# A change to a kernel

A Trainium2 kernel in raw Bass. Each change is traced through the code before it is run; then its result is given, and at the end why.

## The inputs

The reference program's inputs, by name, type and shape:

~~~text
x: float32 [16, 128, 256]
ctx_1024: float32 [16, 128, 256]
L0_attn_Wqkv: float32 [768, 256]
L0_attn_bqkv: float32 [768]
L0_attn_gq: float32 [256]
L0_attn_gk: float32 [256]
L0_attn_Wout: float32 [256, 256]
L0_attn_bout: float32 [256]
L0_attn_gout: float32 [256]
L0_xattn_Wq: float32 [256, 256]
L0_xattn_Wk: float32 [256, 256]
L0_xattn_Wv: float32 [256, 256]
L0_xattn_Wproj: float32 [256, 256]
L0_ffn_attention_mask: float32 [4, 1, 1024, 1024]
L0_ffn_position_ids: int32 [4, 1024]
L0_ffn_router_w: float32 [256, 1]
L0_ffn_router_b: float32 [1]
L0_ffn_wq: float32 [256, 256]
L0_ffn_wk: float32 [256, 256]
L0_ffn_wv: float32 [256, 256]
L0_ffn_wo: float32 [256, 256]
L0_ffn_w1: float32 [256, 1024]
L0_ffn_w2: float32 [1024, 256]
L0_ffn_ln1: float32 [256]
L0_ffn_ln2: float32 [256]
L1_attn_w_qkv: float32 [256, 768]
L1_attn_b_qkv: float32 [768]
L1_attn_w_proj: float32 [256, 256]
L1_attn_b_proj: float32 [256]
L1_xattn_Wq: float32 [256, 256]
L1_xattn_Wk: float32 [256, 256]
L1_xattn_Wv: float32 [256, 256]
L1_xattn_Wo: float32 [256, 256]
L1_xattn_bo: float32 [256]
L1_ffn_router_w: float32 [16, 256]
L1_ffn_bias: float32 [16]
L1_ffn_gate_w: float32 [16, 256, 256]
L1_ffn_up_w: float32 [16, 256, 256]
L1_ffn_down_w: float32 [16, 256, 256]
L1_ffn_sh_gate_w: float32 [256, 512]
L1_ffn_sh_up_w: float32 [256, 512]
L1_ffn_sh_down_w: float32 [512, 256]
~~~

## The kernel

This version passes the check below. Parts that the changes do not touch are left out, as marked.

~~~python
from contextlib import ExitStack
import numpy as np
import concourse.bass as bass
from concourse import mybir
from concourse.alu_op_type import AluOpType as ALU
F32 = mybir.dt.float32
F32R = mybir.dt.float32r
BF16 = mybir.dt.bfloat16
I32 = mybir.dt.int32
ACT = mybir.ActivationFunctionType
AX = mybir.AxisListType
P = 128
B = 16
D = 256
KC = D // P
H = 16
HD = D // H
# ... lines 18 to 20 left out
SCALE = HD ** -0.5
# ... lines 22 to 25 left out
TSEQ = 8
# ... lines 27 to 30 left out
XW = D + 2
# ... lines 32 to 45 left out
NEG = -1e30
# ... lines 47 to 50 left out
def layout(*fields):
    at, where = 0, {}
    for name, width in fields:
        where[name] = slice(at, at + width)
        at += width
    return where, at
# ... lines 57 to 59 left out
ROWS, N_ROWS = layout(("bqkv", 3 * D), ("gq", D), ("gk", D), ("bout", D), ("gout", D), ("ln1", D),
                      ("ln2", D), ("bv", D), ("bproj", D), ("bo", D), ("router_b", 1), ("ebias", E))
COLS, N_COLS = layout(("bqk", 2 * KC), ("router_w", KC))
def constants():
# ... lines 64 to 67 left out
    c[:, CONST["causal"]] = np.where(j <= p, 0.0, NEG)
# ... lines 69 to 85 left out
class Turn:
    def __init__(self, b, p, half):
        self.b, self.p, self.half = b, p, half
        self.peeled = isinstance(b, int)
def turn(b):
    return Turn(b, b % 2, b // 2)
class Step:
    def __init__(self, sem, n, round=0, turns=B):
        self.sem, self.n, self.round, self.turns = sem, n, round, turns
    def again(self, round):
        return Step(self.sem, self.n, round, self.turns)
    def at(self, t, k, back=0):
        return self.n * (t.b + self.turns * self.round - back) + k
    def end(self):
        return self.n * self.turns * (self.round + 1)
def wait(eng, step, t, k, back=0):
    if t.peeled and t.b + step.turns * step.round < back:
        return
    eng.wait_ge(step.sem, step.at(t, k, back))
def wait_end(eng, step):
    eng.wait_ge(step.sem, step.end())
def pipelined(eng, stages, start=0, stop=B, peel=0):
    deepest = max(lag for _, lag in stages)
    first = start + max(deepest + deepest % 2 + 2, peel)
    def iteration(i):
        for stage, lag in stages:
            if start <= i - lag < stop:
                stage(turn(i - lag))
    for i in range(start, first):
        iteration(i)
    with eng.Fori(first // 2, stop // 2) as j:
        for u in (0, 1):
            for stage, lag in stages:
                b = u - lag
                stage(Turn(2 * j + b, b % 2, j + b // 2))
    for i in range(stop, stop + deepest):
        iteration(i)
def chained(eng, rounds):
    deepest = max(lag for _, lag in rounds[0])
    first = deepest + deepest % 2 + 2
    def iteration(i):
        for k, (_, lag) in enumerate(rounds[0]):
            b = i - lag
            if 0 <= b < B * len(rounds):
                rounds[b // B][k][0](turn(b % B))
    for n, stages in enumerate(rounds):
        for i in range(first):
            iteration(B * n + i)
        with eng.Fori(first // 2, B // 2) as j:
            for u in (0, 1):
                for stage, lag in stages:
                    b = u - lag
# ... lines 138 to 143 stand in the diff
        def sb(name, shape, dt=F32):
            return ctx.enter_context(nc.sbuf_tensor(name, shape, dt))
        def sem(name):
# ... lines 147 to 149 left out
        bank = [ctx.enter_context(nc.psum_tensor(f"bank{i}", [P, 512], F32)) for i in range(8)]
        X = sb("X", [P, B, XW])
        const = sb("const", [P, N_CONST])
        rows = sb("rows", [P, N_ROWS])
        cols = sb("cols", [P, N_COLS])
# ... lines 155 to 179 left out
        class Carve:
            def __init__(self, at):
                self.at = at
            def __call__(self, *shape):
                n = int(np.prod(shape))
                self.at += self.at % 2
                view = arena[:, self.at:self.at + n]
                self.at += n
                assert self.at <= ARENA, self.at
# ... lines 189 to 193 left out
        A = Carve(0)
# ... lines 195 to 215 left out
        b_wq = A(KC, D)
        b_wk = A(KC, D)
        b_wv = A(KC, D)
        b_wp = A(KC, D)
        b_A = A(KC, D)
        b_B = A(KC, D)
# ... lines 222 to 233 left out
        c_mask = A(4, P)
        c_posi = A(4)
        c_rw = A(KC, P)
        c_ET = A(B, P)
        c_proc = A(TILES, D)
        weights_end = A.at
        A = Carve(0)
# ... lines 241 to 264 left out
        c_x1 = [A(D) for _ in range(TILES)]
        A = Carve(weights_end)
        c_kexp = A(H, S)
        c_S = [A(H, S) for _ in range(TILES)]
# ... lines 269 to 275 stand in the diff
        d_qT = [A(KC, P) for _ in range(2)]
        d_kT = [A(KC, P) for _ in range(2)]
        d_kexp = [A(H, P) for _ in range(2)]
        d_v = [A(H, HV) for _ in range(2)]
# ... lines 280 to 288 left out
        assert A.at <= PLAIN
        A = Carve(0)
# ... lines 291 to 307 left out
        assert A.at <= PLAIN
# ... lines 309 to 315 left out
        l_bw = sem("l_bw")
        l_cw = sem("l_cw")
# ... lines 318 to 331 left out
        a_vb = step("a_vb", 1)
# ... lines 333 to 351 left out
        b_fold = step("b_fold", 2, 1)
        b_folded = step("b_folded", 2, 1)
        b_qp = step("b_qp", 1)
# ... lines 355 to 364 left out
        c_prep = sem("c_prep")
        c_wp = step("c_wp", 1)
# ... lines 367 to 384 left out
        def tile_major(first, last):
            def at(k, g):
                if first <= k <= last:
                    return TILES * first + (last - first + 1) * g + (k - first) + 1
                return stage_at(k, g)
            return at
# ... lines 391 to 427 left out
        f_wlc = step("f_wlc", 1, NE)
        f_ahc = step("f_ahc", 2, MT)
        f_alc = step("f_alc", 2, MT)
# ... lines 431 to 436 stand in the diff
            eng.sem_inc(held, 1)
        @block.sync
        def _(sp):
# ... lines 440 to 456 left out
            load_x(turn(0))
            sp.dma_start(const[:], a["const"]).then_inc(l_const, 16)
            load_x(turn(1))
            load_x(turn(2))
            sp.dma_start(X[:, :, 0:D], a["x"].rearrange("b p d -> p b d")).then_inc(l_x, 16)
            load_x(turn(3))
            sp.dma_start(b_wq, a["b_wq"]).then_inc(l_bw, 16)
            sp.dma_start(b_wk, a["b_wk"]).then_inc(l_bw, 16)
            sp.dma_start(b_wv, a["b_wv"]).then_inc(l_bw, 16)
            sp.dma_start(b_wp, a["b_wp"]).then_inc(l_bw, 16)
            load_x(turn(4))
            sp.dma_start(c_wqkv, a["c_wqkv"]).then_inc(l_cw, 16)
            sp.dma_start(c_wo, a["c_wo"]).then_inc(l_cw, 16)
            load_x(turn(5))
            sp.dma_start(c_w1, a["c_w1"]).then_inc(l_cw, 16)
            load_x(turn(6))
            sp.dma_start(c_w2, a["c_w2"]).then_inc(l_cw, 16)
            load_x(turn(7))
            sp.dma_start(c_mask, a["mask"]).then_inc(l_cw, 16)
            sp.dma_start(c_posi.bitcast(I32), a["pos"]).then_inc(l_cw, 16)
            with sp.Fori(4, B // 2) as j:
                for u in (0, 1):
                    load_x(Turn(2 * j + u, u, j))
            load_ctx_b(turn(0))
            load_ctx_b(turn(1))
            with sp.Fori(1, B // 2) as j:
                for u in (0, 1):
                    load_ctx_b(Turn(2 * j + u, u, j))
# ... lines 485 to 488 left out
            load_ctx_e(turn(0))
            load_ctx_e(turn(1))
            with sp.Fori(1, B // 2) as j:
                for u in (0, 1):
                    load_ctx_e(Turn(2 * j + u, u, j))
            sp.dma_start(f_ws[0], a["f_w"][0]).then_inc(l_ew[0], 16)
            sp.wait_ge(normed.sem, normed.again(E_).end())
            sp.dma_start(f_ws[1], a["f_w"][1]).then_inc(l_ew[1], 16)
            with sp.Fori(1, NE // 2) as j:
# ... lines 498 to 500 left out
            for b in range(B):
                sp.wait_ge(normed.sem, normed.again(F_).at(turn(b), 1))
# ... lines 503 to 506 left out
        def _(pool):
            def copy_x(round, before):
                step_ = copied.again(XT[round])
                def stage(t):
                    wait(pool, normed.again(before), t, 1)
                    wait(pool, turned.again(XT[round]), t, 1, back=2)
                    pool.tensor_copy(xs[t.p][:], X[:, t.b, 0:D]).then_inc(step_.sem, 1)
                return stage
            def ln_power(round):
                st, rs, nd = stats.again(round), rstd.again(round), normed.again(round)
                def stage(t):
                    wait(pool, st, t, 2)
                    wait(pool, nd, t, 1, back=2)
                    pool.tensor_tensor(lr[t.p][:, 0:1], mv[t.p][:, 1:2], c("ln_eps"), ALU.add).then_inc(rs.sem, 1)
                    wait(pool, rs, t, 1)
                    pool.tensor_tensor(lr[t.p][:, 1:2], lr[t.p][:, 0:1], c("half")[:, 0:1], ALU.pow).then_inc(rs.sem, 1)
                return stage
            pool.wait_ge(l_const, 16)
            def a_swap_(t):
# ... lines 526 to 534 left out
            def a_turn_(t):
# ... lines 536 to 538 left out
            def a_rms_(t):
# ... lines 540 to 543 left out
                pool.tensor_tensor(a_r[t.p], a_ms[t.p], c("half"), ALU.pow).then_inc(a_rms.sem, 1)
            def a_orms_(t):
                wait(pool, a_osq, t, 1)
                wait(pool, a_y, t, 1, back=2)
# ... lines 548 to 559 stand in the diff
                    pool.tensor_scalar(c_st[g][0:S, 1 + k:2 + k], c_st[g][0:S, k:k + 1], FFN_EPS, None,
                                       ALU.add).then_inc(c_pool, 1)
                    pool.wait_ge(c_pool, 2 * (k // 2 * TILES + g) + 1)
                    pool.tensor_tensor(c_st[g][0:S, 4 + k:5 + k], c_st[g][0:S, 1 + k:2 + k], c("half", S)[:, 0:1],
# ... lines 564 to 568 left out
            pipelined(pool, [(c_ets_, 0), (ln_power(C_), 3)])
            rounds = []
            for n, round in enumerate((D_, E_)):
                def d_kx_(t, n=n):
                    kx = d_kx.again(n)
                    wait(pool, d_sp.again(n), t, NQ, back=2)
                    for k in range(KC):
                        wait(pool, d_qkc.again(n), t, k + 1)
                        pool.tensor_tensor(d_kexp[t.p][:, k * HH:(k + 1) * HH, :],
                                           d_kT[t.p][:, k:k + 1, :].to_broadcast([P, HH, P]),
                                           c("heads").unsqueeze(2).to_broadcast([P, HH, P]),
                                           ALU.mult).then_inc(kx.sem, 1)
                def d_xb_(t, n=n, round=round):
# ... lines 582 to 584 left out
                    pool.tensor_tensor(d_xb[t.p], X[:, t.b, 0:D], row("bproj" if n == 0 else "bo"),
                                       ALU.add).then_inc(d_xbc.sem, 1)
                rounds.append([(ln_power(round), 4), (copy_x(round, round - 1), 0), (d_xb_, 3), (d_kx_, 1)])
# ... lines 588 to 600 left out
            def f_low(j, last=False):
                for i in range(2 * G):
                    f_al_(Turn(2 * G * j + i, i % 2, 0))
# ... lines 604 to 609 left out
            def f_power(g):
                for b in range(TG * g, TG * (g + 1)):
                    ln_power(F_)(turn(b))
            f_wl_(0, 0)
            pipelined(pool, [(copy_x(F_, E_), 0)])
            f_low(0)
            with pool.Fori(1, NE // 2 - 1) as j:
# ... lines 617 to 620 left out
        def _(pe):
            def turn_x(round, free=None):
                tu = turned.again(XT[round])
                def stage(t):
                    wait(pe, copied.again(XT[round]), t, 1)
                    wait(pe, xt_done.again(XT[round]), t, 1, back=1)
                    if free is not None and t.peeled:
                        free(t)
                    for k in range(KC):
                        m = pe.transpose(bank[0][:, k * P:(k + 1) * P], xs[t.p][:, k * P:(k + 1) * P], ident)
                    m.then_inc(tu.sem, 1)
                return stage
            def product(o, lhs, rhs):
                n = len(lhs)
                for k in range(n):
                    m = pe.matmul(o, lhs[k], rhs[k], start=k == 0, stop=k == n - 1)
                return m
# ... lines 638 to 642 left out
            def a_qkp_(t):
                pe.wait_ge(l_inT[t.p], 16 * (t.half + 1))
                wait(pe, a_qkb, t, 1, back=1)
                product(bank[1][:, 0:2 * D], [inT[t.p][:, k, :] for k in range(KC)],
                        [a_w[:, k, 0:2 * D] for k in range(KC)]).then_inc(a_qkp.sem, 1)
            def a_vp_(t):
                wait(pe, a_vb, t, 1, back=1)
                product(bank[2][:, 0:D], [inT[t.p][:, k, :] for k in range(KC)],
                        [a_w[:, k, 2 * D:3 * D] for k in range(KC)]).then_inc(a_vp.sem, 1)
            def a_kv_(t):
# ... lines 653 to 656 left out
                wait(pe, a_vb, t, 1)
# ... lines 658 to 663 left out
            def a_nd_(t):
# ... lines 665 to 671 left out
            def a_atp_(t):
# ... lines 673 to 675 left out
            def a_op_(t):
                if t.peeled and t.b == 0:
                    pe.wait_ge(l_awo, 16)
                wait(pe, a_atc, t, 1)
# ... lines 680 to 693 stand in the diff
                if t.peeled and t.b == 0:
                    wait_end(pe, b_folded)
                for k in range(KC):
                    m = product(bank[1][:, k * P:(k + 1) * P], [b_A[:, j, k * P:(k + 1) * P] for j in range(KC)],
                                [xT[t.p][:, j, :] for j in range(KC)])
                m.then_inc(b_qp.sem, 1)
            def b_v_(t):
                pe.wait_ge(l_inT[t.p], 16 * (B // 2 + t.half + 1))
                wait(pe, b_vc, t, 1, back=1)
                product(bank[2][:, 0:D], [inT[t.p][:, k, :] for k in range(KC)],
                        [b_B[:, k, :] for k in range(KC)]).then_inc(b_vp.sem, 1)
            def b_s_(t):
# ... lines 706 to 710 left out
                product(bank[3][:, 0:P], [b_qT[t.p][:, k, :] for k in range(KC)],
                        [inT[t.p][:, k, :] for k in range(KC)]).then_inc(b_sp.sem, 1)
            def b_pT_(t):
# ... lines 714 to 718 left out
            def b_y_(t):
                wait(pe, b_pTc, t, 2)
                wait(pe, b_vc, t, 1)
                wait(pe, b_y, t, 1, back=1)
# ... lines 723 to 729 stand in the diff
                if t.peeled and t.b == 0:
                    pe.wait_ge(c_prep, 4)
# ... lines 732 to 738 stand in the diff
                    if first:
                        wait_end(pe, b_y)
                        wait_end(pe, a_ob)
                    m = 3 if not t.peeled else min(t.b, 3)
                    wait(pe, c_hot, t, 1)
                    wait(pe, c_Uc, t, 1, back=1)
                    pe.matmul(bank[3][:, 0:S], c_mask[:, m, :], c_E[t.p][:, 0:S], start=True, stop=True)\
                      .then_inc(c_Up.sem, 1)
                    wait(pe, c_ETc, t, 1, back=1)
                    pe.transpose(bank[5][0:S, 0:P], c_E[t.p][:, 0:S], ident).then_inc(c_ETp.sem, 1)
                    pe.matmul(bank[2 + 4 * g][0:S, 0:XW], c_E[t.p][:, 0:S], X[:, t.b, :],
                              start=first, stop=last).then_inc(c_gp.sem, 1)
                return stage
            def c_masks_(g):
                def stage(t):
                    first, last = t.peeled and t.b == TSEQ * g, t.peeled and t.b == TSEQ * (g + 1) - 1
                    wait(pe, c_Uc, t, 1)
                    pe.matmul(bank[4 + 3 * g][0:S, 0:S], c_U[t.p][:, 0:S], c_E[t.p][:, 0:S],
                              start=first, stop=last).then_inc(c_mp.sem, 1)
                return stage
            for g in range(TILES):
                pipelined(pe, [(c_masks_(g), 2), (c_gather_(g), 1)], TSEQ * g, TSEQ * (g + 1), peel=4)
            pe.wait_ge(l_cw, 96)
            tiles = [(g, turn(g)) for g in range(TILES)]
            for g, t in tiles:
                pe.wait_ge(c_dve, dve_at(1, g))
                if g == 0:
                    wait_end(pe, xt_done.again(XT[C_]))
# ... lines 767 to 770 left out
            for g, t in tiles:
# ... lines 772 to 777 left out
                product(bank[2 + g][0:S, 0:2 * D], lhs, [c_wqkv[:, k, 0:2 * D] for k in range(KC)])\
                    .then_inc(c_pe, 1)
            for g, t in tiles:
                lhs = [c_hT[:, k, g * S:(g + 1) * S] for k in range(KC)]
                product(bank[4 + g][0:S, 0:D], lhs, [c_wqkv[:, k, 2 * D:3 * D] for k in range(KC)])\
# ... lines 783 to 819 left out
            for g, t in tiles:
                pe.wait_ge(c_act, act_at(6, g))
                product(bank[4 * g + 2][0:S, 0:D], [c_oT[g][:, k, :] for k in range(KC)],
# ... lines 823 to 830 left out
            for q in range(FC // 2):
                o = bank[(0, 1, 4, 5)[q]]
                for i in range(2):
                    f = 2 * q + i
                    m = product(o[:, i * TILES * S:(i + 1) * TILES * S],
# ... lines 836 to 839 left out
            for g, t in tiles:
                product(bank[4 * g + 2][0:S, 0:D], [c_gT[:, f, g * S:(g + 1) * S] for f in range(FC)],
                        [c_w2[:, f, :] for f in range(FC)]).then_inc(c_pe, 1)
            def c_scatter_(g):
                def stage(t):
                    wait(pe, c_etsc, t, 1)
                    wait(pe, c_y, t, 1, back=2)
                    if t.peeled and t.b == TSEQ * g:
                        pe.wait_ge(c_dve, dve_at(14, 1))
                    pe.matmul(bank[t.p][:, 0:D], c_ets[t.p][0:S], c_proc[0:S, g, :], start=True, stop=True)\
                      .then_inc(c_sp.sem, 1)
                return stage
            for g in range(TILES):
                pipelined(pe, [(c_scatter_(g), 0)], TSEQ * g, TSEQ * (g + 1), peel=2)
            rounds = []
            for n, round in enumerate((D_, E_)):
# ... lines 856 to 860 left out
                def d_turn_(t, n=n, round=round):
                    wait(pe, d_atc.again(n), t, 1, back=4)
                    turn_x(round, bank0_free)(t)
                def d_proj_(t, n=n, round=round, weight=weight):
# ... lines 865 to 871 left out
                    for k in range(KC):
                        product(bank[1][:, k * P:(k + 1) * P], [wq[:, j, k * P:(k + 1) * P] for j in range(KC)],
# ... lines 874 to 887 left out
                def d_scores_(r, n=n):
                    def stage(t):
                        if r % 2 == 0:
                            wait(pe, d_qkc.again(n), t, KC + r // 2 + 1)
                            wait(pe, d_kx.again(n), t, r // 2 + 1)
                        if r < 2:
                            wait(pe, d_max.again(n), t, 2 * (NQ + r - 1), back=1)
                        else:
                            wait(pe, d_max.again(n), t, 2 * (r - 1))
                        o = bank[3 + r % 2]
                        m = pe.matmul(o[:], d_qT[t.p][:, r // 2, :],
                                      d_kexp[t.p][:, QH * r:QH * (r + 1), :].rearrange("p a b -> p (a b)"),
                                      start=True, stop=n == 0)
                        if n == 1:
                            for i in range(QH):
                                m = pe.matmul(o[:, i * P:(i + 1) * P], ident_bf[:], causal_bf[:],
                                              start=False, stop=i == QH - 1)
                        m.then_inc(d_sp.sem, 1)
                    return stage
                def d_pT_(r, n=n):
                    def stage(t):
                        wait(pe, d_exp.again(n), t, r + 1)
                        if r < 2:
                            wait(pe, d_pTc.again(n), t, NQ + r - 1, back=1)
                        else:
                            wait(pe, d_pTc.again(n), t, r - 1)
                        for i in range(QH):
                            m = pe.transpose(bank[5 + r % 2][:, i * P:(i + 1) * P], d_S[t.p][:, QH * r + i, :], ident)
                        m.then_inc(d_pTp.sem, 1)
                    return stage
                def d_pv_(r, n=n):
                    def stage(t):
                        wait(pe, d_pTc.again(n), t, r + 1)
                        if r == 0:
                            wait(pe, d_vc.again(n), t, 1)
                            wait(pe, d_div.again(n), t, 2, back=1)
                        for h in range(QH * r, QH * (r + 1)):
                            m = pe.matmul(bank[7][:, h * HV:(h + 1) * HV], d_pT[t.p][:, h, :], d_v[t.p][:, h, :],
                                          start=True, stop=True)
                        m.then_inc(d_pv.sem, 1)
                    return stage
                def d_atp_(t, n=n, round=round):
# ... lines 930 to 933 left out
                    else:
                        wait(pe, xt_done.again(XT[round]), Turn(t.b + 3, 0, 0), 1)
                    transposes(bank[0][:, D:2 * D], lambda k: d_at[t.p][:, k * P:(k + 1) * P], KC, P)\
                        .then_inc(d_atp.sem, 1)
                def d_out_(t, n=n, weight=weight):
# ... lines 939 to 942 left out
                    else:
                        wait(pe, d_vc.again(n), Turn(t.b + 2, 0, 0), 1)
                    product(bank[2][:, D:2 * D], [d_atT[t.p][:, k, :] for k in range(KC)],
# ... lines 946 to 951 left out
            def f_lg_(t):
                wait(pe, xt_done.again(XT[F_]), t, 1)
                wait(pe, f_lc, t, 1, back=2)
                product(bank[1 + t.p][:, 0:E], [xT[t.p][:, k, :] for k in range(KC)],
                        [f_rw[:, k, :] for k in range(KC)]).then_inc(f_lp.sem, 1)
            def f_turn_(t):
# ... lines 958 to 960 left out
                turn_x(F_)(t)
            pipelined(pe, [(f_turn_, 0), (f_lg_, 1)])
# ... lines 963 to 965 left out
            def split_product(o, lhs, rhs):
                n = len(lhs)
                for k in range(n):
                    for i, (x_, y_) in enumerate(((0, 0), (0, 1), (1, 0))):
# ... lines 970 to 992 left out
            def pair(j):
                for i in range(2 * G):
                    g, p = i % G, i // G
                    f_up(Turn(2 * G * j + i, i % 2, 0), p, g, 2 * j + p)
                    if i or not isinstance(j, int):
                        f_down(Turn(2 * G * j + i - 1, (i - 1) % 2, 0), (i - 1) // G % 2)
            pair(0)
            with pe.Fori(1, NE // 2) as j:
                pair(j)
            f_down(turn(MT - 1), 1)
        @block.scalar
        def _(act):
            act.dma_start(a_w, a["a_w"]).then_inc(l_aw, 16)
            first = ROWS["gk"].stop
            act.dma_start(rows[:, 0:first], a["rows"][0:first].partition_broadcast(P)).then_inc(l_rows, 16)
            act.dma_start(a_wout, a["a_wout"]).then_inc(l_awo, 16)
            act.dma_start(rows[:, first:], a["rows"][first:].partition_broadcast(P)).then_inc(l_rest, 16)
            act.dma_start(cols[:], a["cols"]).then_inc(l_rest, 16)
            def copy_xT(round, before, reader):
                xd = xt_done.again(XT[round])
                def stage(t):
                    wait(act, turned.again(XT[round]), t, 1)
                    if t.peeled and t.b < 2:
                        if round == E_:
                            wait(act, before, t, 1, back=2)
                        elif before is not None:
                            wait_end(act, before)
                    else:
                        wait(act, reader, t, 1, back=2)
                    if round == F_:
                        wait(act, f_xlc, t, 1, back=2)
                    act.copy(xT[t.p][:], bank[0][:, 0:D].rearrange("p (k t) -> p k t", k=KC)).then_inc(xd.sem, 1)
                return stage
            def a_sq_(t):
# ... lines 1027 to 1031 left out
            def a_relu_(t):
# ... lines 1033 to 1039 left out
            def a_fTc_(t):
                wait(act, a_fTp, t, 1)
                wait(act, a_nd, t, 1, back=2)
                act.copy(a_fT[t.p], bank[4][:, 0:D].rearrange("p (k t) -> p k t", k=KC)).then_inc(a_fTc.sem, 1)
            def a_atc_(t):
                wait(act, a_atp, t, 1)
                wait(act, a_op, t, 1, back=2)
                act.copy(a_atT[t.p], bank[6][:, 0:D].rearrange("p (k t) -> p k t", k=KC)).then_inc(a_atc.sem, 1)
            def a_osq_(t):
# ... lines 1049 to 1059 stand in the diff
                act.copy(b_qT[t.p], bank[1][:, 0:D].rearrange("p (k t) -> p k t", k=KC)).then_inc(b_qc.sem, 1)
            def b_exp_(t):
                wait(act, b_max, t, 1)
                wait(act, b_pTp, t, 1, back=2)
# ... lines 1064 to 1070 stand in the diff
                act.copy(c_U[t.p][:, 0:S], bank[3][:, 0:S]).then_inc(c_Uc.sem, 1)
                wait(act, c_ETp, t, 1)
                act.copy(c_ET[0:S, t.b, :], bank[5][0:S, 0:P]).then_inc(c_ETc.sem, 1)
            def c_wc_(t):
# ... lines 1075 to 1081 stand in the diff
                act.wait_ge(c_dve, dve_at(0, g))
                act.activation(c_sqs[g][0:S, 0, :], c_sel[g][0:S, 0:D], ACT.Square, scale=D ** -0.5, accum_out=c_st[g][0:S, 0:1])\
                   .then_inc(c_act, 1)
            for g in tiles:
                act.wait_ge(c_pe, pe_at(0, g))
                act.copy(c_hT[:, :, g * S:(g + 1) * S], bank[g][:, 0:KC * S].rearrange("p (k t) -> p k t", k=KC))\
                   .then_inc(c_act, 1)
            for g in tiles:
# ... lines 1090 to 1092 left out
                act.copy(c_v[g][0:S, :, 0:HD], bank[4 + g][0:S, 0:D].rearrange("p (h d) -> p h d", h=H))\
                   .then_inc(c_act, 1)
            for g in tiles:
                act.wait_ge(c_pe, pe_at(3, g))
                act.mul(c_qT[g], bank[6 + g][:, 0:KC * S].rearrange("p (k t) -> p k t", k=KC), SCALE)\
                   .then_inc(c_act, 1)
            for g in tiles:
# ... lines 1100 to 1102 left out
                for r in range(NQ):
                    m = act.copy(c_pT[g][0:S, QH * r:QH * (r + 1), :],
                                 bank[4 * g + r][0:S, 0:QH * S].rearrange("p (a b) -> p a b", a=QH))
                m.then_inc(c_act, 1)
            for g in tiles:
                act.wait_ge(c_pe, pe_at(7, g))
                act.copy(c_oT[g], bank[4 * g + 1][:, 0:KC * S].rearrange("p (k t) -> p k t", k=KC))\
# ... lines 1110 to 1114 left out
            for g in tiles:
                act.wait_ge(c_pe, pe_at(9, g))
                act.copy(c_hT[:, :, g * S:(g + 1) * S],
# ... lines 1118 to 1125 left out
            for n, round in enumerate((D_, E_)):
                def d_qkc_(t, n=n):
# ... lines 1128 to 1131 left out
                    for k in range(KC):
                        act.activation(d_kT[t.p][:, k, :], bank[1][:, D + k * P:D + (k + 1) * P], ACT.Identity,
                                       bias=cols[:, KC + k:KC + k + 1] if n == 0 else 0.0).then_inc(qk.sem, 1)
                    for k in range(KC):
                        act.activation(d_qT[t.p][:, k, :], bank[1][:, k * P:(k + 1) * P], ACT.Identity, scale=SCALE,
                                       bias=d_bq[:, k:k + 1] if n == 0 else 0.0).then_inc(qk.sem, 1)
                def d_exp_(r, n=n):
                    def stage(t):
                        wait(act, d_max.again(n), t, 2 * r + 2)
                        v = d_S[t.p][:, QH * r:QH * (r + 1), :]
                        act.activation(v, v, ACT.Exp).then_inc(d_exp.sem, 1)
                    return stage
                def d_pTc_(r, n=n):
                    def stage(t):
                        wait(act, d_pTp.again(n), t, r + 1)
                        wait(act, d_pv.again(n), t, NQ, back=2)
                        act.copy(d_pT[t.p][:, QH * r:QH * (r + 1), :],
                                 bank[5 + r % 2][:].rearrange("p (a b) -> p a b", a=QH)).then_inc(d_pTc.sem, 1)
                    return stage
                def d_atc_(t, n=n):
                    wait(act, d_atp.again(n), t, 1)
                    wait(act, d_op.again(n), t, 1, back=2)
                    act.copy(d_atT[t.p], bank[0][:, D:2 * D].rearrange("p (k t) -> p k t", k=KC))\
                       .then_inc(d_atc.sem, 1)
                reader = d_vp.again(n) if n == 0 else d_qkp.again(n)
                before = c_wp if n == 0 else d_vp.again(1)
                rounds.append([(d_exp_(0), 2), (d_exp_(1), 2), (copy_xT(round, before, reader), 0), (d_exp_(2), 2),
# ... lines 1159 to 1161 left out
            def f_wh_(e, p):
# ... lines 1163 to 1165 left out
                act.copy(f_wh[p][:], f_ws[p]).then_inc(f_whc.sem, 1)
            f_wh_(0, 0)
            def f_xh_(t):
                wait(act, xt_done.again(XT[F_]), t, 1)
                act.copy(f_xh[:].rearrange("p k (b t) -> p k b t", b=B)[:, :, t.b, :], xT[t.p][:])\
                    .then_inc(f_xhc.sem, 1)
            pipelined(act, [(copy_xT(F_, d_qkp.again(1), f_lp), 0), (f_xh_, 1)])
# ... lines 1173 to 1179 left out
            def f_ah_(m):
                for c_ in range(KC):
                    wait(act, f_mul, m, c_ + 1)
                    wait(act, f_dp, m, 2, back=2)
                    act.copy(f_ah[m.p][:, c_, :], f_a[m.p][:, c_, :]).then_inc(f_ahc.sem, 1)
            def f_high(j, last=False):
                for i in range(2 * G):
                    m = Turn(2 * G * j + i, i % 2, 0)
# ... lines 1188 to 1194 left out
            with act.Fori(1, NE // 2 - 1) as j:
# ... lines 1196 to 1198 left out
        def _(dve):
            def ln_stats(round):
                def stage(t):
                    ln_bn(round)(t)
                    ln_aggr(round)(t)
                return stage
            def ln_bn(round):
                def stage(t):
                    if round in (A_, C_):
                        wait(dve, a_y if round == A_ else c_y, t, 2 if round == A_ else 1)
                    dve.bn_stats(bn[t.p][:], y[t.p][:]).then_inc(stats.sem, 1)
                return stage
            def ln_aggr(round):
                st = stats.again(round)
                def stage(t):
                    wait(dve, rstd.again(round), t, 1, back=2)
                    wait(dve, st, t, 1)
                    hold(dve)
                    dve.bn_aggr(mv[t.p][:], bn[t.p][:]).then_inc(st.sem, 1)
                return stage
            def ln_final(round, to=None):
                nd = normed.again(round)
                def stage(t):
                    wait(dve, rstd.again(round), t, 2)
                    o = X[:, t.b, 0:D] if to is None else to(t)
                    dve.tensor_scalar(o, y[t.p][:], mv[t.p][:, 0:1], lr[t.p][:, 1:2], ALU.subtract, ALU.mult)\
                       .then_inc(nd.sem, 1)
                return stage
# ... lines 1227 to 1232 left out
            for i, gain in enumerate(("gq", "gk")):
# ... lines 1234 to 1240 left out
            def a_qkb_(t):
# ... lines 1242 to 1246 left out
            def a_vb_(t):
                wait(dve, a_vp, t, 1)
                wait(dve, a_kvp, t, 1, back=2)
                dve.tensor_tensor(a_v[t.p][:, :, 0:P], bank[2][:, 0:D].rearrange("p (k n) -> p k n", k=KC),
                                  row("bqkv")[:, 2 * D:3 * D].rearrange("p (k n) -> p k n", k=KC), ALU.add)\
                   .then_inc(a_vb.sem, 1)
            def a_rope_(t):
# ... lines 1254 to 1256 left out
            def a_kvm_(t):
# ... lines 1258 to 1260 left out
                dve.tensor_tensor(a_kv[t.p][:, :, 0:P], kv[:, :, 0:P],
                                  c("blocks").unsqueeze(1).to_broadcast([P, KC, P]), ALU.mult).then_inc(a_kvm.sem, 1)
                dve.tensor_tensor(a_kv[t.p][:, :, P:NW], kv[:, :, P:P + 1].to_broadcast([P, KC, HH]),
                                  c("heads").unsqueeze(1).to_broadcast([P, KC, HH]), ALU.mult).then_inc(a_kvm.sem, 1)
            def a_div_(t):
# ... lines 1266 to 1272 left out
                dve.tensor_tensor(a_at[t.p].rearrange("p (k h d) -> p k h d", k=KC, h=HH),
                                  nd[:, :, 0:P].rearrange("p k (h d) -> p k h d", h=HH),
                                  a_rden[t.p].unsqueeze(3).to_broadcast([P, KC, HH, HD]), ALU.mult)\
                   .then_inc(a_div.sem, 1)
            def a_ob_(t):
# ... lines 1278 to 1283 left out
            def a_y_(t):
                wait(dve, a_orms, t, 2)
                wait(dve, normed, t, 1, back=2)
                dve.scalar_tensor_tensor(out=y[t.p][:], in0=a_o[t.p], scalar=a_or[t.p][:, 1:2], in1=row("gout"),
                                         op0=ALU.mult, op1=ALU.mult).then_inc(a_y.sem, 1)
            def a_sum_(t):
                if t.peeled and t.b == 0:
# ... lines 1291 to 1298 stand in the diff
                dve.tensor_copy(b_v[t.p], bank[2][:, 0:D]).then_inc(b_vc.sem, 1)
            def b_max_(t):
                wait(dve, b_sp, t, 1)
# ... lines 1302 to 1305 left out
            def b_pTc_(t):
# ... lines 1307 to 1312 left out
            def b_y_(t):
                wait(dve, b_yp, t, 1)
                wait(dve, b_pTc, t, 1)
                wait(dve, normed.again(B_), t, 1, back=2)
                dve.scalar_tensor_tensor(out=y[t.p][:], in0=bank[5][:, 0:D], scalar=b_rsum[t.p],
# ... lines 1318 to 1330 stand in the diff
                wait(dve, c_wc, t, 1)
                wait(dve, c_kept, t, 1, back=2)
                dve.tensor_tensor_reduce(c_cmp[t.p][:, 0, :], w, ident, 1.0, 0.0, ALU.mult, ALU.add, col)\
                   .then_inc(c_cnt.sem, 1)
                wait(dve, c_cnt, t, 1)
                dve.tensor_scalar(c_cmp[t.p][:, 1, :], w, col, 0.0, ALU.is_gt, ALU.add,
                                  accum_out=gt).then_inc(c_cnt.sem, 1)
                dve.tensor_scalar(c_cmp[t.p][:, 2, :], w, col, 0.0, ALU.is_ge, ALU.add,
                                  accum_out=ge).then_inc(c_cnt.sem, 1)
# ... lines 1340 to 1346 stand in the diff
                m.then_inc(c_place, 1)
                dve.wait_ge(c_place, n_place[0])
            wait_end(dve, c_kept)
# ... lines 1350 to 1355 left out
            place(dve.tensor_copy(X[:, :, D:D + 1], c_counts[:, :, 0:1]))
# ... lines 1357 to 1361 left out
            pipelined(dve, [(c_hot_, 0)])
# ... lines 1363 to 1368 left out
            def done(m):
# ... lines 1370 to 1372 left out
            for g in tiles:
                wait(dve, c_gp, turn(TSEQ * (g + 1) - 1), 1)
                chain(dve.tensor_copy(c_sel[g][0:S], bank[2 + 4 * g][0:S, 0:XW]))
                wait(dve, c_mp, turn(TSEQ * (g + 1) - 1), 1)
                done(dve.tensor_tensor(c_msk[g][0:S], bank[4 + 3 * g][0:S, 0:S], c("apart", S), ALU.add))
            for g in tiles:
                dve.wait_ge(c_pool, 2 * g + 2)
                done(dve.scalar_tensor_tensor(out=c_hn[g][0:S], in0=c_sel[g][0:S, 0:D], scalar=c_st[g][0:S, 4:5],
                                              in1=row("ln1", S), op0=ALU.mult, op1=ALU.mult))
            two_pi = [6.28125, 1.93500518798828125e-3, 3.0199159819e-7]
            for g in tiles:
# ... lines 1384 to 1393 left out
                done(dve.tensor_scalar(c_arg[g][0:S, 0, :], r, -PI, PI, ALU.max, ALU.min))
            for g in tiles:
                dve.wait_ge(c_pe, pe_at(1, g))
                done(dve.tensor_copy(c_x[g][0:S], bank[2 + g][0:S, 0:2 * D]))
            for g in tiles:
# ... lines 1399 to 1403 left out
                bc = lambda v: v.unsqueeze(1).to_broadcast([S, 2 * H, 8])
# ... lines 1405 to 1409 left out
                done(dve.tensor_tensor(c_z[g][0:S], c_z[g][0:S], c_x[g][0:S], ALU.add))
            for g in tiles:
# ... lines 1412 to 1414 left out
                for k in range(KC):
                    kT = bank[6 + g][:, (KC + k) * S:(KC + k + 1) * S]
                    done(dve.tensor_tensor(c_kexp[:, k * HH:(k + 1) * HH, :],
                                           kT.unsqueeze(1).to_broadcast([P, HH, S]),
                                           c("heads").unsqueeze(2).to_broadcast([P, HH, S]), ALU.mult))
            for g in tiles:
                dve.wait_ge(c_pe, pe_at(4, g))
                for r in range(NQ):
                    m = dve.tensor_tensor(c_S[g][0:S, QH * r:QH * (r + 1), :],
                                          bank[4 * g + r][0:S, 0:QH * S].rearrange("p (a b) -> p a b", a=QH),
                                          c_msk[g][0:S].unsqueeze(1).to_broadcast([S, QH, S]), ALU.add)
                done(m)
                dve.wait_ge(c_dve, dve_at(7, g))
                done(dve.tensor_reduce(c_mx[g][0:S], c_S[g][0:S], AX.X, ALU.max))
                dve.wait_ge(c_dve, dve_at(8, g))
                done(dve.tensor_tensor(c_S[g][0:S], c_S[g][0:S], c_mx[g][0:S].unsqueeze(2).to_broadcast([S, H, S]),
                                       ALU.subtract))
            for g in tiles:
# ... lines 1433 to 1435 left out
                done(dve.tensor_tensor(c_at[g][0:S].rearrange("p (h d) -> p h d", h=H), o[:, :, 0:HD],
                                       c_rs[g][0:S].unsqueeze(2).to_broadcast([S, H, HD]), ALU.mult))
            for g in tiles:
                dve.wait_ge(c_pe, pe_at(8, g))
                done(dve.tensor_tensor(c_x1[g][0:S], bank[4 * g + 2][0:S, 0:D], c_sel[g][0:S, 0:D], ALU.add))
            for g in tiles:
                dve.wait_ge(c_pool, 2 * (TILES + g) + 2)
                done(dve.scalar_tensor_tensor(out=c_hn[g][0:S], in0=c_x1[g][0:S], scalar=c_st[g][0:S, 6:7],
                                              in1=row("ln2", S), op0=ALU.mult, op1=ALU.mult))
            for g in tiles:
                dve.wait_ge(c_pe, pe_at(10, g))
                done(dve.tensor_tensor(c_x1[g][0:S], bank[4 * g + 2][0:S, 0:D], c_x1[g][0:S], ALU.add))
            for g in tiles:
                dve.wait_ge(c_dve, dve_at(13, g))
                done(dve.tensor_scalar(c_proc[0:S, g, :], c_x1[g][0:S], c_sel[g][0:S, D:D + 1], None, ALU.mult))
            def c_y_(t):
                wait(dve, c_sp, t, 1)
                wait(dve, normed.again(C_), t, 1, back=2)
                dve.scalar_tensor_tensor(out=y[t.p][:], in0=X[:, t.b, 0:D],
                                         scalar=keep1[:, bass.ds(t.b, 1)],
                                         in1=bank[t.p][:, 0:D], op0=ALU.mult, op1=ALU.add).then_inc(c_y.sem, 1)
            pipelined(dve, [(ln_final(C_), 2), (ln_aggr(C_), 1), (c_y_, 0), (ln_bn(C_), 0)])
            dve.tensor_scalar(d_bq, cols[:, 0:KC], SCALE, None, ALU.mult).then_inc(d_prep, 1)
# ... lines 1459 to 1461 left out
            for n, round in enumerate((D_, E_)):
# ... lines 1463 to 1472 left out
                def d_max_(r, n=n):
                    dm = d_max.again(n)
                    def stage(t):
                        wait(dve, d_sp.again(n), t, r + 1)
                        s_ = bank[3 + r % 2][:].rearrange("p (a b) -> p a b", a=QH)
                        mx = d_mx[t.p][:, QH * r:QH * (r + 1)]
                        dve.tensor_reduce(mx, s_, AX.X, ALU.max).then_inc(dm.sem, 1)
                        wait(dve, dm, t, 2 * r + 1)
                        wait(dve, d_pTp.again(n), t, NQ, back=2)
                        dve.tensor_tensor(d_S[t.p][:, QH * r:QH * (r + 1), :], s_,
                                          mx.unsqueeze(2).to_broadcast([P, QH, P]), ALU.subtract).then_inc(dm.sem, 1)
# ... lines 1484 to 1517 left out
            def f_acc_(m, g, e):
                for i in range(TG):
# ... lines 1520 to 1523 left out
                    dve.scalar_tensor_tensor(out=X[:, b, 0:D],
                                             in0=bank[4 + 2 * m.p + i // 2][:, (i % 2) * D:(i % 2 + 1) * D],
                                             scalar=f_comb[:, b, bass.ds(e, 1)],
                                             in1=X[:, b, 0:D], op0=ALU.mult, op1=ALU.add).then_inc(f_acc.sem, 1)
# ... lines 1528 to 1537 left out
            at = 0
# ... lines 1539 to 1590 left out
            def f_stats_(t):
                st = stats.again(F_)
                wait(dve, rstd.again(F_), t, 1, back=2)
                wait(dve, f_acc, turn(MT - G + t.b // TG), t.b % TG + 1)
                dve.bn_stats(bn[t.p][:], X[:, t.b, 0:D]).then_inc(st.sem, 1)
# ... lines 1596 to 1618 left out
def kernel(x, ctx_1024, L0_attn_Wqkv, L0_attn_bqkv, L0_attn_gq, L0_attn_gk, L0_attn_Wout, L0_attn_bout, L0_attn_gout,
# ... lines 1620 to 1672 left out
    done = run_bass_kernel_spmd(nc, [given], core_ids=[0])
    return done.results[0]["out_x"]
~~~

## The check

Each version is built for the chip and then run in the instruction-level simulator with its race detector on. The run must end, and the outputs must be finite and agree with the reference within bounds. A version can fail by a data race, a semaphore race, a deadlock, NaN or inf, wrong values, a read of memory that it has not written, or a refusal by the build. The simulator fills memory that was never written with NaN and refuses most reads of bytes that still belong to an earlier tile. The race detector takes semaphore waits and drains, with what follows from them, as order. Queue order serves between TensorE's matmuls and transposes, except in the row-tile case below; on another engine it does not order a compute instruction's write after an earlier compute instruction's read, whatever the distance. It also counts as data races, when nothing orders them, two engines on one PSUM bank and 32-partition quadrant, reads included; two matmuls from different row tiles of one tiling mode into one bank and quadrant; and two Pool instructions in which different Q7 cores both read or both write the same 16 partitions, the cores being counted from each operand's start partition. A wait on an engine's compute instruction covers its earlier compute instructions. Most reads of SBUF or PSUM bytes last written under another tensor's name are refused, padding included.

## Change 1, to the kernel above

~~~diff
--- before.py
+++ after.py
@@ -138,6 +138,31 @@
                     stage(Turn(2 * j + b, b % 2, j + b // 2))
     for i in range(deepest):
         iteration(B * len(rounds) + i)
+def overlapped(eng, *pipelines):
+    def iteration(k, i):
+        stages, _, between = pipelines[k]
+        if i in between:
+            between[i]()
+        for stage, lag in stages:
+            if 0 <= i - lag < B:
+                stage(turn(i - lag))
+    done = 0
+    for k, (stages, _, _) in enumerate(pipelines):
+        deepest = max(lag for _, lag in stages)
+        first = max(deepest + deepest % 2 + 2, done + done % 2)
+        for i in range(done, first):
+            iteration(k, i)
+        with eng.Fori(first // 2, B // 2) as j:
+            for u in (0, 1):
+                for stage, lag in stages:
+                    b = u - lag
+                    stage(Turn(2 * j + b, b % 2, j + b // 2))
+        done = 0
+        for i in range(B, B + deepest):
+            iteration(k, i)
+            if k + 1 < len(pipelines) and i >= pipelines[k + 1][1]:
+                iteration(k + 1, done)
+                done += 1
 def build(nc, a):
     out = a["out"]
     with ExitStack() as ctx:
@@ -269,7 +294,6 @@
         c_mx = [A(H) for _ in range(TILES)]
         c_pT = [A(H, S) for _ in range(TILES)]
         c_gT = A(FC, TILES * S)
-        print("C end", A.at, "A weights_end", weights_end)
         A = Carve(0)
         d_w = [A(KC, 4 * D) for _ in range(2)]
         d_bq = A(KC)
@@ -431,6 +455,7 @@
         f_dp = step("f_dp", 2, MT)
         f_acc = step("f_acc", TG, MT)
         A_, B_, C_, D_, E_, F_ = range(6)
+        AFTER_A, AFTER_B = 17, 16
         XT = {B_: 0, C_: 1, D_: 2, E_: 3, F_: 4}
         block = ctx.enter_context(nc.Block())
         def hold(eng):
@@ -548,12 +573,14 @@
                 pool.tensor_tensor(a_or[t.p][:, 0:1], a_oms[t.p], c("rms_eps")[:, 0:1], ALU.add).then_inc(a_orms.sem, 1)
                 wait(pool, a_orms, t, 1)
                 pool.tensor_tensor(a_or[t.p][:, 1:2], a_or[t.p][:, 0:1], c("half")[:, 0:1], ALU.pow).then_inc(a_orms.sem, 1)
-            pipelined(pool, [(ln_power(A_), 6), (a_orms_, 5), (a_swap_, 1), (a_turn_, 1), (a_rms_, 1)])
-            pipelined(pool, [(copy_x(B_, A_), 0), (ln_power(B_), 5)])
             def c_kept_(t):
                 wait(pool, c_cnt, t, 4)
                 pool.tensor_copy(c_counts[:, t.b, :], c_small[t.p]).then_inc(c_kept.sem, 1)
-            pipelined(pool, [(copy_x(C_, B_), 0), (c_kept_, 4)])
+            overlapped(pool,
+                ([(ln_power(A_), 6), (a_orms_, 5), (a_swap_, 1), (a_turn_, 1),
+                 (a_rms_, 1)], 0, {}),
+                ([(copy_x(B_, A_), 0), (ln_power(B_), 5)], AFTER_A, {}),
+                ([(copy_x(C_, B_), 0), (c_kept_, 4)], AFTER_B, {}))
             for k in (0, 2):
                 for g in range(TILES):
                     pool.wait_ge(c_act, act_at(0 if k == 0 else 7, g))
@@ -680,14 +707,14 @@
                 wait(pe, a_ob, t, 1, back=1)
                 product(bank[7][:, 0:D], [a_atT[t.p][:, k, :] for k in range(KC)],
                         [a_wout[:, k, :] for k in range(KC)]).then_inc(a_op.sem, 1)
-            pipelined(pe, [(a_nd_, 4), (a_kv_, 3), (a_qkp_, 0), (a_atp_, 4), (a_vp_, 1), (a_op_, 4)])
-            pe.wait_ge(l_bw, 64)
-            wait_end(pe, a_vb)
-            for n, (o, wl, wr) in enumerate(((bank[1], b_wq, b_wk), (bank[2], b_wv, b_wp))):
-                for k in range(KC):
-                    m = product(o[:, k * D:(k + 1) * D], [wl[:, e, k * P:(k + 1) * P] for e in range(KC)],
-                                [wr[:, e, :] for e in range(KC)])
-                m.then_inc(b_fold.sem, 1)
+            def b_fold_():
+                pe.wait_ge(l_bw, 64)
+                wait_end(pe, a_vb)
+                for o, wl, wr in ((bank[1], b_wq, b_wk), (bank[2], b_wv, b_wp)):
+                    for k in range(KC):
+                        m = product(o[:, k * D:(k + 1) * D], [wl[:, e, k * P:(k + 1) * P] for e in range(KC)],
+                                    [wr[:, e, :] for e in range(KC)])
+                    m.then_inc(b_fold.sem, 1)
             def b_q_(t):
                 wait(pe, xt_done.again(XT[B_]), t, 1)
                 wait(pe, b_qc, t, 1, back=1)
@@ -723,7 +750,6 @@
                 if t.peeled and t.b == 0:
                     wait_end(pe, a_div)
                 pe.matmul(bank[5][:, 0:D], b_pT[t.p], b_v[t.p], start=True, stop=True).then_inc(b_yp.sem, 1)
-            pipelined(pe, [(b_pT_, 3), (b_s_, 2), (turn_x(B_), 0), (b_q_, 1), (b_v_, 2), (b_y_, 3)])
             def c_w_(t):
                 wait(pe, xt_done.again(XT[C_]), t, 1)
                 wait(pe, c_wc, t, 1, back=1)
@@ -732,7 +758,12 @@
                     wait_end(pe, b_qc)
                 product(bank[1][:, 0:P], [c_rw[:, k, :] for k in range(KC)],
                         [xT[t.p][:, k, :] for k in range(KC)]).then_inc(c_wp.sem, 1)
-            pipelined(pe, [(turn_x(C_), 0), (c_w_, 1)])
+            overlapped(pe,
+                ([(a_nd_, 4), (a_kv_, 3), (a_qkp_, 0), (a_atp_, 4), (a_vp_, 1),
+                 (a_op_, 4)], 0, {}),
+                ([(b_pT_, 3), (b_s_, 2), (turn_x(B_), 0), (b_q_, 1), (b_v_, 2),
+                 (b_y_, 3)], AFTER_A, {1: b_fold_}),
+                ([(turn_x(C_), 0), (c_w_, 1)], AFTER_B, {}))
             def c_gather_(g):
                 def stage(t):
                     first, last = t.peeled and t.b == TSEQ * g, t.peeled and t.b == TSEQ * (g + 1) - 1
@@ -1049,11 +1080,11 @@
                 wait(act, a_ob, t, 1)
                 wait(act, a_orms, t, 1, back=2)
                 act.activation(a_sqs[t.p][:, 2, :], a_o[t.p], ACT.Square, scale=D ** -0.5, accum_out=a_oms[t.p]).then_inc(a_osq.sem, 1)
-            pipelined(act, [(a_osq_, 5), (a_fTc_, 3), (a_sq_, 1), (a_relu_, 2), (a_atc_, 4)])
-            act.wait_ge(b_fold.sem, 1)
-            act.mul(b_A, bank[1][:].rearrange("p (k n) -> p k n", k=KC), SCALE).then_inc(b_folded.sem, 1)
-            act.wait_ge(b_fold.sem, 2)
-            act.copy(b_B, bank[2][:].rearrange("p (k n) -> p k n", k=KC)).then_inc(b_folded.sem, 1)
+            def b_folded_():
+                act.wait_ge(b_fold.sem, 1)
+                act.mul(b_A, bank[1][:].rearrange("p (k n) -> p k n", k=KC), SCALE).then_inc(b_folded.sem, 1)
+                act.wait_ge(b_fold.sem, 2)
+                act.copy(b_B, bank[2][:].rearrange("p (k n) -> p k n", k=KC)).then_inc(b_folded.sem, 1)
             def b_qc_(t):
                 wait(act, b_qp, t, 1)
                 wait(act, b_sp, t, 1, back=2)
@@ -1064,7 +1095,6 @@
                 wait(act, b_pTc, t, 1, back=2)
                 act.activation(b_p[t.p], b_s[t.p], ACT.Exp, bias=b_nmax[t.p], scale=-1.0,
                                accum_out=b_sum[t.p]).then_inc(b_exp.sem, 1)
-            pipelined(act, [(copy_xT(B_, None, b_qp), 0), (b_qc_, 1), (b_exp_, 2)])
             def c_U_(t):
                 wait(act, c_Up, t, 1)
                 wait(act, c_mp, t, 1, back=2)
@@ -1075,7 +1105,10 @@
                 wait(act, c_wp, t, 1)
                 wait(act, c_cnt, t, 4, back=2)
                 act.activation(c_wr[t.p], bank[1][:, 0:P], ACT.Identity, bias=row("router_b")).then_inc(c_wc.sem, 1)
-            pipelined(act, [(copy_xT(C_, b_qp, c_wp), 0), (c_wc_, 1)])
+            overlapped(act,
+                ([(a_osq_, 5), (a_fTc_, 3), (a_sq_, 1), (a_relu_, 2), (a_atc_, 4)], 0, {}),
+                ([(copy_xT(B_, None, b_qp), 0), (b_qc_, 1), (b_exp_, 2)], AFTER_A, {1: b_folded_}),
+                ([(copy_xT(C_, b_qp, c_wp), 0), (c_wc_, 1)], AFTER_B, {}))
             pipelined(act, [(c_U_, 0)])
             tiles = range(TILES)
             for g in tiles:
@@ -1291,8 +1324,6 @@
                     dve.wait_ge(l_x, 16)
                 wait(dve, a_y, t, 1)
                 dve.tensor_tensor(y[t.p][:], y[t.p][:], X[:, t.b, 0:D], ALU.add).then_inc(a_y.sem, 1)
-            pipelined(dve, [(a_ob_, 5), (ln_aggr(A_), 6), (a_div_, 4), (a_kvm_, 3), (ln_final(A_), 6),
-                            (a_rope_, 2), (a_y_, 5), (a_qkb_, 0), (a_sum_, 5), (a_vb_, 1), (ln_bn(A_), 5)])
             def b_vc_(t):
                 wait(dve, b_vp, t, 1)
                 wait(dve, b_yp, t, 1, back=2)
@@ -1318,13 +1349,13 @@
                                          in1=X[:, t.b, 0:D], op0=ALU.mult, op1=ALU.add).then_inc(b_y.sem, 1)
                 wait(dve, b_y, t, 1)
                 ln_stats(B_)(t)
-            pipelined(dve, [(b_y_, 4), (b_pTc_, 3), (b_max_, 2), (ln_final(B_), 4), (b_vc_, 2)])
-            dve.wait_ge(l_cw, 96)
-            dve.tensor_copy(c_rw, cols[:, COLS["router_w"]].unsqueeze(2).to_broadcast([P, KC, P])).then_inc(c_prep, 1)
-            dve.tensor_scalar(c_mask, c_mask, NEG, None, ALU.max).then_inc(c_prep, 1)
-            dve.tensor_copy(X[:, 0:3, D + 1:D + 2], c_posi.bitcast(I32)[:, 0:3].unsqueeze(2)).then_inc(c_prep, 1)
-            dve.tensor_copy(X[:, 3:B, D + 1:D + 2],
-                            c_posi.bitcast(I32)[:, 3:4].unsqueeze(2).to_broadcast([P, B - 3, 1])).then_inc(c_prep, 1)
+            def c_prep_():
+                dve.wait_ge(l_cw, 96)
+                dve.tensor_copy(c_rw, cols[:, COLS["router_w"]].unsqueeze(2).to_broadcast([P, KC, P])).then_inc(c_prep, 1)
+                dve.tensor_scalar(c_mask, c_mask, NEG, None, ALU.max).then_inc(c_prep, 1)
+                dve.tensor_copy(X[:, 0:3, D + 1:D + 2], c_posi.bitcast(I32)[:, 0:3].unsqueeze(2)).then_inc(c_prep, 1)
+                dve.tensor_copy(X[:, 3:B, D + 1:D + 2],
+                                c_posi.bitcast(I32)[:, 3:4].unsqueeze(2).to_broadcast([P, B - 3, 1])).then_inc(c_prep, 1)
             def c_cnt_(t):
                 w = c_wr[t.p]
                 col, gt, ge, tie = (c_small[t.p][:, i:i + 1] for i in range(4))
@@ -1340,7 +1371,12 @@
                 dve.scalar_tensor_tensor(out=c_cmp[t.p][:, 3, :], in0=w, scalar=col, in1=c("before"),
                                          op0=ALU.is_equal, op1=ALU.mult, accum_out=tie)\
                    .then_inc(c_cnt.sem, 1)
-            pipelined(dve, [(c_cnt_, 0)])
+            overlapped(dve,
+                ([(a_ob_, 5), (ln_aggr(A_), 6), (a_div_, 4), (a_kvm_, 3),
+                 (ln_final(A_), 6), (a_rope_, 2), (a_y_, 5), (a_qkb_, 0), (a_sum_, 5),
+                 (a_vb_, 1), (ln_bn(A_), 5)], 0, {}),
+                ([(b_y_, 4), (b_pTc_, 3), (b_max_, 2), (ln_final(B_), 4), (b_vc_, 2)], AFTER_A, {}),
+                ([(c_cnt_, 0)], AFTER_B, {0: c_prep_}))
             n_place = [0]
             def place(m):
                 n_place[0] += 1
~~~

### Trace

**1. The hunks in order.**
- `overlapped` is added. It runs several pipelines of B = 16 turns, and a pipeline's tail iterations are interleaved with the next pipeline's first ones.
- A `print` is removed.
- `AFTER_A, AFTER_B = 17, 16` is added.
- Pool: phases A, B and C go into one call (`xs`, `copied`, `rstd`, `c_kept`).
- PE: `b_fold_` (banks 1 and 2) becomes a between-call at B's iteration 1. Phases A, B and C (banks 0 to 7) are merged.
- ACT: `b_folded_` likewise (`b_A`, `b_B`). The three phases are merged.
- DVE: `c_prep_` (`c_rw`, `c_mask`, column `D + 1` of X) becomes a between-call at C's iteration 0. The three phases are merged, with `c_cnt_` at lag 0.

No buffer, shape or operand is new. Only issue order changes.

**2. `overlapped` by hand.** (k,i) stands for `iteration(k, i)`. In the tail the order is (k,i), then (k+1,done) once i reaches the next pipeline's threshold.
- A to B, from i = 17. PE (deepest 4) has tail 16..19, so B iterations 0..2 run early. ACT (5) runs 0..3 early; Pool and DVE (6) run 0..4 early.
- B to C, from i = 16. PE (3) runs C's 0..2 after i = 16, 17, 18. ACT (2) runs 0..1. DVE (4) runs 0..3 after 16..19. Pool (5) runs 0..4.
- Resumption: for PE in B, `first = max(6, 4)` = 6, so `range(3, 6)` is peeled and the loop is `Fori(3, 8)`. For Pool in C, `max(6, 6)` = 6, so 5 is peeled. For DVE in C, `max(2, 4)` = 4.

No turn is skipped or run twice, and each between key (0 or 1) is met in a tail.

**3. Do shared counters keep their order at A to B?** `normed` counts A's finals and then B's. DVE runs `ln_final(A_)` of turn 15 at (0,21), and `ln_final(B_)` of turn 0 first at (1,4), right after it. On Pool, `ln_power(A_)` of 15 is at (0,21), while `ln_power(B_)` of 0 is at (1,5), after the tail. `ln_bn(A_)` of 15 is at (0,20) and `ln_aggr(A_)` of 15 at (0,21), both before `ln_stats(B_)` in (1,4). Seventeen is the earliest start that gives this, so the values stay in sequence.

**4. Is the fold's use of banks 1 and 2 ordered?** `b_fold_` runs at PE (1,1), after (0,18), and first does `wait_end(pe, a_vb)`. DVE issues `a_vb_(15)` at (0,16), later than `a_qkb_(15)` at i = 15, so the wait covers the last phase A readers of both banks. `b_q_(0)` then does `wait_end(pe, b_folded)` before it rewrites bank 1, and `b_v_(0)` follows on PE. Closed.

What phase A does with bank 0, which `turn_x(B_)` writes early, lies in left-out lines.

**5. Can A to B lock up?** DVE at (1,2), after (0,19), waits in `b_max_(0)` for `b_sp` of 0 from PE (1,2), after PE (0,19).
- PE (0,19) holds `a_op_(15)`, which waits for `a_atc` of 15 (ACT (0,19)) and `a_ob` of 14 (DVE (0,19)). Both come before the blocked point.
- `b_s_(0)` needs `b_qT`, from ACT (1,1). That follows `b_folded_`, which needs PE's fold at (1,1), which needs only `a_vb`.
- `b_vc_(0)` needs `b_v_(0)`, behind `turn_x(B_)` of 2 and `b_q_(1)`. Those use Pool (1,2) and ACT (1,1). Pool's `a_orms_(14)` before it uses `a_osq` of 14 from ACT (0,19).
- DVE (1,4) runs `b_y_(0)` on `b_yp` of 0 from PE (1,3), and then needs `rstd` from Pool (1,5), whose `copy_x` of 5 needs only `turned` of 3 from PE (1,3).

The chain always points backward, so A to B drains on the printed waits.

**6. Can B to C lock up? First, DVE.** After (1,16), which holds `b_y_(12)`, `b_pTc_(13)`, `b_max_(14)`, `ln_final(B_)` of 12 and `b_vc_(14)`, DVE runs (2,0). That calls `c_prep_`, then `c_cnt_(0)`, whose first wait is `wait(dve, c_wc, t, 1)`: `c_wc` ≥ 1. DVE issues nothing later until this is met. In particular `b_pTc_(14)` (lag 3, so i = 17) sits behind it in (1,17).

**7. Who meets `c_wc` ≥ 1?** ACT's `c_wc_` has lag 1, so turn 0 runs in ACT (2,1), after ACT (1,17). It does `wait(act, c_wp, t, 1)`. ACT (1,17) holds only `b_exp_(15)` of the B stages, which waits for `b_max` of 15. DVE issues `b_max_(15)` at (1,17) as well. So ACT already stops there, behind the blocked DVE.

**8. And `c_wp`?** PE's `c_w_` has lag 1, so turn 0 is in PE (2,1), after PE (1,17). PE (1,17) runs `b_pT_(14)`, `b_s_(15)`, `b_v_(15)` and `b_y_(14)`. `b_y_` begins with `wait(pe, b_pTc, t, 2)` for turn 14. A wait for count 2 means at least two increments per turn, and DVE has run `b_pTc_` only through 13. The body of `b_pTc_` is left out, but it is a DVE stage at lag 3 in the printed list, and PE cannot receive turn 14's count from any issued instruction.

Two cycles therefore stand:
- DVE `c_cnt_(0)` waits for ACT `c_wc_(0)`, queued behind ACT `b_exp_(15)`, which waits for DVE `b_max_(15)`, queued behind DVE `c_cnt_(0)`.
- DVE `c_cnt_(0)` waits for ACT `c_wc_(0)`, which needs PE `c_w_(0)`, queued behind PE `b_y_(14)`, which waits for DVE `b_pTc_(14)`, queued behind `c_cnt_(0)`.

**9. Could a wait be satisfied otherwise?** `c_wc` is incremented only in `c_wc_`, and no earlier round of it is shown. `b_max` of 15 could pass early only if its counter ran ahead, but it is a per-turn count of DVE's own `b_max_`, issued in order. Each engine has its own instruction stream and program counter, as the Trainium skill's architecture overview puts it, and a wait on a later instruction of a blocked stream has no escape. The old code ran all of DVE's B tail before `c_cnt_`, so the cycle is new.

**10. Remaining places.** On Pool, `c_kept_(0)` at (2,4) waits for `c_cnt` of 0, which never arrives; this is a consequence, not a cause. `copied`, `turned` and `xt_done` change round between i = 15 and i = 16 on their own engines, so their order holds. `c_prep_` writes X column `D + 1`, which the phase B accesses of `0:D` do not touch.

**11. Weighing.** The circular wait depends only on issue order, so it is met on every schedule, near the end of phase B. An earlier data race would have to lie in the left-out phase A bank lines, and nothing printed shows one. The forecast is a hang: DVE sits at `c_cnt_(0)`, ACT at `b_exp_(15)` and PE at `b_y_(14)`.

Verdict before the run: it deadlocks (chance of passing: 3 in 100).

### Result

The version deadlocked.

~~~text
DeadlockException: Deadlock detected!
simulate(): machine quiescent with 10 timeline(s) still parked — deadlock:
  Core 0: ACT waits for DVE, DVE waits for ACT.
  The program has branches, so an instruction said to be still to come may never run.
  Core 0: ACT is stuck at I-5771 (EventSemaphore, just before kernel.py:1096): b_max (Sem154) is 15 and must be >= 16. DVE I-10217 (ISA, kernel.py:1335) would add 1, but comes 16 instructions after I-7811, where DVE is stuck.
  Core 0: DVE is stuck at I-7811 (CustomDveAnt, kernel.py:1364): c_wc (Sem162) is 0 and must be >= 1. ACT I-5777 (Activation, kernel.py:1107) would add 1, but comes 4 instructions after I-5771, where ACT is stuck; 5 more instructions would add to it.
  Core 0: PL is stuck at I-625 (EventSemaphore, just before kernel.py:545): stats (Sem121) is 58 and must be >= 60. DVE I-7821 (BNStats, kernel.py:1242) would add 1, but comes 7 instructions after I-7811, where DVE is stuck; 81 more instructions would add to it.
  Core 0: PE is stuck at I-2206 (EventSemaphore, just before kernel.py:752): b_pTc (Sem157) is 28 and must be >= 30. DVE I-7828 (Reciprocal, kernel.py:1340) would add 1, but comes 11 instructions after I-7811, where DVE is stuck; 3 more inst
~~~

## Trying a fix

Steps 6 to 8 hold. DVE at `c_wc` 0 of 1 is `c_cnt_(0)`, ACT at `b_max` 15 of 16 is `b_exp_(15)`, and PE at `b_pTc` 28 of 30 is `b_y_(14)`. The fault is lag 0 in `[(c_cnt_, 0)]`; `c_prep_` must stay early, for PE's `c_w_(0)`.

~~~diff
--- before.py
+++ after.py
@@ -1377,5 +1377,5 @@
                  (a_vb_, 1), (ln_bn(A_), 5)], 0, {}),
                 ([(b_y_, 4), (b_pTc_, 3), (b_max_, 2), (ln_final(B_), 4), (b_vc_, 2)], AFTER_A, {}),
-                ([(c_cnt_, 0)], AFTER_B, {0: c_prep_}))
+                ([(c_cnt_, 1)], AFTER_B, {0: c_prep_}))
             n_place = [0]
             def place(m):
~~~

`c_cnt_(0)` now follows DVE (1,17), which issues `b_max_(15)` and `b_pTc_(14)`; ACT and PE then reach `c_wc_(0)` and `c_w_(0)`. `c_cnt_(1)` follows (1,18), and `c_cnt_(2)`, which needs Pool (2,4), follows (1,19), the last of B. `c_prep_` stays at (2,0), ahead of PE (1,18). The loop starts at turn 3 and the tail ends at 15. What remains is a race in left-out phase C buffers that the deadlock hid; that risk looks modest. Chance of passing: 85 in 100.

The patched version passed the check.

The run confirms that the patched version ends without deadlock or detected race, so the feared race in left-out phase C buffers did not show; it was not run on a chip. The patch cures the fault. It gives up one step of overlap on DVE: `c_cnt_(0)` to `c_cnt_(2)` each come one tail iteration of B later, while `c_prep_` stays where the change put it. The printed lines show no second place to mend.

## Why change 1 failed

The deciding rule is in the code and the message: an engine's stream does not pass its own unmet wait. The Trainium skill's architecture page gives each engine its own instruction stream, synchronised through semaphores, so a chip would hang too (not run). Before the change, `pipelined` ran over all of B on DVE before `c_cnt_`, which kept these waits apart.

The trace in hindsight. The forecast was right, by the real cause; steps 6 to 8 decided it. The message reports the cycle of ACT and DVE and PE's stop on `b_pTc`; the link of the second cycle through `c_wp` is read from the code. Step 10 is false in "On Pool, `c_kept_(0)` at (2,4) waits": Pool stops earlier, at `ln_power(B_)` of turn 13 in B's iteration 18, needing `stats` 2·(13+16)+2 = 60 and finding 58. Step 5 is false twice: the fold "needs only `a_vb`" omits `pe.wait_ge(l_bw, 64)`, and `copy_x` of 5 "needs only `turned` of 3" omits its wait on `normed`. Neither changes the result. The message shows ACT, DVE, PE and Pool stopped late in B, which bears out step 5's conclusion that A to B drains; the patched version's pass bears it out again. Steps 4 and 8 leaned partly on left-out lines for bank readers and for `b_pTc_`; the count 28 after 14 turns confirms two per turn.

To carry over. When a pipeline's first turns are interleaved with the tail of the one before, compare each consumer's lag with its producer's on other engines, and list which tail increments the early wait holds back that the producer's engine, or any engine it waits for in turn, still needs before it can reach the producer.
